# A change to a kernel

A Trainium2 kernel in raw Bass. Each change is traced through the code before it is run; then its result is given, and at the end why.

## The inputs

From the reference program:

~~~python
kernel_name = 'mk_audio_tower_d2_tok_audfeat512_r4_de65a2'
~~~

The reference program's inputs, by name, type and shape:

~~~text
x: float32 [32, 256, 7]
L0_tok_W: float32 [128, 4680]
L0_tok_b: float32 [128]
L0_attn_Wq: float32 [128, 128]
L0_attn_bq: float32 [128]
L0_attn_Wk: float32 [128, 128]
L0_attn_bk: float32 [128]
L0_ffn_Wr: float32 [128, 8]
L0_ffn_br: float32 [8]
L0_ffn_W1: float32 [8, 128, 512]
L0_ffn_b1: float32 [8, 512]
L0_ffn_W2: float32 [8, 512, 128]
L0_ffn_b2: float32 [8, 128]
L1_attn_Wq: float32 [128, 128]
L1_attn_bq: float32 [128]
L1_attn_Wk: float32 [128, 128]
L1_attn_bk: float32 [128]
L1_attn_Wv: float32 [128, 128]
L1_attn_bv: float32 [128]
L1_attn_Wo: float32 [128, 128]
L1_attn_bo: float32 [128]
L1_attn_rel_k: float32 [137, 16]
L1_attn_rel_v: float32 [137, 16]
L1_ffn_gate_w: float32 [64, 128]
L1_ffn_w1: float32 [64, 128, 64]
L1_ffn_w3: float32 [64, 128, 64]
L1_ffn_w2: float32 [64, 64, 128]
L1_ffn_sw1: float32 [128, 128]
L1_ffn_sw3: float32 [128, 128]
L1_ffn_sw2: float32 [128, 128]
~~~

## The kernel

This version passes the check below. Parts that the changes do not touch are left out, as marked.

~~~python
import concourse.bass as bass
from concourse import mybir
from contextlib import ExitStack
import numpy as np
FP32 = mybir.dt.float32
FP32R = mybir.dt.float32r
BF16 = mybir.dt.bfloat16
U32 = mybir.dt.uint32
I32 = mybir.dt.int32
ALU = mybir.AluOpType
ACT = mybir.ActivationFunctionType
AX = mybir.AxisListType
P = 128
B, T, CIN, D = 32, 256, 7, 128
# ... lines 15 to 20 left out
class Bench:
# ... lines 22 to 31 left out
    def sb(self, name, shape, dt=FP32):
        return self.stack.enter_context(self.nc.sbuf_tensor(f"{self.stage}_{name}", shape, dt))
    def ps(self, name, shape, dt=FP32):
        return self.stack.enter_context(self.nc.psum_tensor(f"{self.stage}_{name}", shape, dt))
    def sem(self, name):
        self.sems.append(self.nc.alloc_semaphore(f"{self.stage}_{name}"))
        return self.sems[-1]
# ... lines 39 to 41 left out
        self.sb = {name: bench.sb(name, shape) for name, (shape, _) in tensors.items()}
# ... lines 43 to 48 left out
    def __init__(self, eng, sem, base=0):
        self.eng, self.sem, self.n = eng, sem, base
# ... lines 51 to 86 left out
    after, upto, ident = K["after"], K["upto"], K["ident"]
# ... lines 88 to 90 left out
        x1 = m.sb("x1", [P, 2, B * CIN])
# ... lines 92 to 110 left out
        bias = m.sb("bias", [P, D])
# ... lines 112 to 121 left out
        x_in, w_in, zeroed = m.sem("x_in"), m.sem("w_in"), m.sem("zeroed")
        vec, v_ready, e1_ready = m.sem("vec"), m.sem("v_ready"), m.sem("e1_ready")
# ... lines 124 to 364 left out
                def accumulate(b, s, first=False):
                    if s == 0:
                        pe.wait_ge(r2v_rest, b + 1)
                    if not first:
                        pe.wait_ge(feat_rest, 2 * b - 1 + s)
                    to = a3_ps[:, s].rearrange("p j c -> p (j c)")
                    for k in range(2):
                        if s == 1:
                            nc.tensor.matmul(to, after_r[:, P:T], r2v_p[k][:, 0, :], start=(k == 0), stop=False)
                        last = nc.tensor.matmul(to, after_r[:, 0:P], r2v_p[k][:, s, :],
                                                start=(k == 0 and s == 0), stop=(k == 1))
                    last.then_inc(acc_ready, 1)
# ... lines 377 to 477 left out
        vec, var_ready, std_ready = m.sem("vec"), m.sem("var_ready"), m.sem("std_ready")
# ... lines 479 to 506 left out
    return nc.scalar.activation(out, one_tile(h, n), ACT.Identity, bias=one_column(shift, n), scale=one_column(rstd, n))
# ... lines 508 to 510 left out
E1N, HID1, CAP, TOPK1 = 64, 64, 256, 2
SLOTS1 = E1N * CAP
REGION = (NT + 1) * P
# ... lines 514 to 517 left out
ROW_AT, SHARE_AT = D, D + 1
# ... lines 519 to 522 left out
def fuzzy_attention(nc, K, h, mean, rstd, stats, weights, x_slots, no_token, tables, cleared, behind):
    ident = K["ident"]
    INV = 1.0 / 0.3
    U = 8
    CT = 2 * G
    N = NT // CT
    NB = 5
    wide, small = [P, CT, E0], [P, CT]
# ... lines 531 to 534 left out
        wq_sb, wk_sb, bq_sb, bk_sb, gate_sb, bias_sb = (weights.sb[n] for n in "wq wk bq bk gate gate_bias".split())
        x = ring("x", [P, 2, D], U)
        xT, qT, kT = (ring(n, [P, T]) for n in ("xT", "qT", "kT"))
# ... lines 538 to 543 left out
        logit_ps, count_ps = (out_ps[k][:, 0, D:D + CT * E0].rearrange("p (t e) -> p t e", e=E0) for k in range(2))
# ... lines 545 to 549 left out
        at = [m.sb(f"at_u{j}", small, U32) for j in range(NB)]
        logits, mask = m.sb("logits", wide), m.sb("mask", wide)
        onehot, first = ring("onehot", wide), ring("first", small)
        both = [m.sb(f"both{j}", wide, BF16) for j in range(2)]
        before, chunk_sum = m.sb("before", [P, E0]), m.sb("chunk_sum", [P, E0])
# ... lines 555 to 561 left out
        tick = m.sb("tick", [P, 1])
# ... lines 563 to 749 left out
                def read_turned(b):
                    act.wait_ge(turned, b + 1)
                    if b >= 2:
                        act.wait_ge(qk_done, b - 1)
                    nc.scalar.activation(xT[b % 2][:], turn_ps[:, 0, :], ACT.Copy).then_inc(xT_ready, 1)
# ... lines 755 to 843 left out
                def scores(b):
                    r = b % 2
                    pe.wait_ge(qk_ready, b + 1)
                    if b >= 2:
                        pe.wait_ge(e_ready, b - 1)
                    for s in range(2):
                        last = nc.tensor.matmul(score_ps[r][:, s, 0:L], qT[r][:, s * P:(s + 1) * P],
                                                kT[r][:, 0:L], start=True, stop=True)
                    last.then_inc(score_done, 1)
# ... lines 853 to 881 left out
                def route(c):
                    pe.wait_ge(yT_ready, 2 * c + 2)
                    pe.wait_ge(h_ready, min(G * c + 9, B))
                    if c >= 1:
                        pe.wait_ge(both_ready, c)
                    for t in range(CT):
                        last = nc.tensor.matmul(logit_ps[:, t, :], yT[t // G][:, t % G, :], gate_sb[:],
                                                start=True, stop=True)
                    last.then_inc(logit_done, 1)
                def count(c):
                    j = c % 2
                    pe.wait_ge(both_ready, c + 1)
                    pe.wait_ge(h_ready, min(G * c + 10, B))
                    if c >= 1:
                        pe.wait_ge(at_ready, c)
                    nc.tensor.matmul(count_ps, K["after_b"][:], both[j][:], start=True, stop=False,
                                     skip_group_check=True)
                    for t in range(CT - 1):
                        n = CT - 1 - t
                        nc.tensor.matmul(count_ps[:, t + 1:CT, :], K["ones_b"][:],
                                         both[j][:, t:t + 1, :].to_broadcast([P, n, E0]),
                                         start=False, stop=False, skip_group_check=True)
                    nc.tensor.matmul(count_ps, K["ones_b"][:], before_b[j][:].unsqueeze(1).to_broadcast(wide),
                                     start=False, stop=True, skip_group_check=True).then_inc(count_done, 1)
# ... lines 906 to 962 left out
def experts_top1(nc, K, x_slots, y0_rows, tile_expert, tile_at, loaded):
    ident = K["ident"]
# ... lines 965 to 967 left out
    with Bench(nc, "exp0") as m:
# ... lines 969 to 972 left out
        xT = [m.sb(f"xT{j}", [P, P]) for j in range(2)]
        hid = [m.sb(f"hid{j}", [P, HC, P]) for j in range(2)]
        y = [m.sb(f"y{j}", [P, D]) for j in range(U)]
        tick = m.sb("tick", [P, 1])
# ... lines 977 to 988 left out
        with nc.Block() as block:
# ... lines 990 to 1061 left out
            def _(act):
                def read_turned(i, j):
                    n = U * i + j
                    act.wait_ge(turned, n + 1)
                    if old(i, j, 2):
                        act.wait_ge(hid_done, n - 1)
                    nc.scalar.activation(xT[j % 2][:], turn_ps[j % 2][:, 0:P], ACT.Copy).then_inc(xT_ready, 1)
# ... lines 1069 to 1127 left out
RB = 2
# ... lines 1129 to 1135 stand in the diff
NBLK = T // BQ
UB = 4
NU = NBLK // UB
# ... lines 1139 to 1144 stand in the diff
def near_tiles(blk):
# ... lines 1146 to 1158 left out
def relative_attention(nc, K, h, mean, rstd, stats, o_rows, q_rows, weights, x1_slots, xT_rows, placed):
    SCALE = 1.0 / float(D) ** 0.5
    ident = K["ident"]
# ... lines 1162 to 1174 stand in the diff
        rv = m.sb("rv", [P, 2, NBLK // 2, QUAD * HD])
# ... lines 1176 to 1181 left out
        t_flat = t_ps[:].rearrange("p t n k -> p t (n k)")
        rv_ps, o_t = t_flat[:, 0, 0:UB * QUAD * HD].rearrange("p (n c) -> p n c", n=UB), t_flat[:, 1, 0:T]
        pa_bank, pb_bank = m.ps("pa", [P, 2 * T]), m.ps("pb", [P, 2 * T])
        pa, pb = pa_bank[:, 0:T], pb_bank[:, 0:T]
# ... lines 1186 to 1206 stand in the diff
        first_real, rank_b = m.sb("first_real", small, BF16), m.sb("rank_b", [P, E1N], BF16)
        onehot = [m.sb(f"onehot{k}", wide, BF16) for k in range(TOPK1)]
        both = [m.sb(f"both{j}", wide, BF16) for j in range(2)]
        before, before_b, chunk_sum = m.sb("before", [P, E1N]), m.sb("before_b", [P, E1N], BF16), m.sb("chunk_sum", [P, E1N])
        work = [m.sb(f"work{k}", wide) for k in range(TOPK1)]
# ... lines 1212 to 1235 stand in the diff
            return not isinstance(b, int) or 0 <= b < B
        def after(b, n):
            return not isinstance(b, int) or b >= n
# ... lines 1239 to 1243 left out
            tail()
# ... lines 1245 to 1269 stand in the diff
                        if c == 1 and after(b, 1):
# ... lines 1271 to 1276 left out
                    sp.dma_start(rv_tok[:, s, :].rearrange("q (h d) -> q h d", h=H), diagonal).then_inc(rv_in, 16)
                def keep_turned(b):
                    sp.wait_ge(route_read, b + 1)
                    sp.dma_start(xT_rows[:, b * T:(b + 1) * T], turned1[b % 2][:, 0:T]).then_inc(xt_out[b % 2], 16)
                def step(b, r):
                    if after(b, 1):
# ... lines 1283 to 1297 stand in the diff
                    sp.wait_ge(xt_out[j], 16 * B // 2)
            @block.tensor
            def _(pe):
                def turn_x(b):
                    pe.wait_ge(x_ready, b + 1)
                    if after(b, 1):
                        pe.wait_ge(v_ready, b)
# ... lines 1305 to 1310 left out
                def project_q(b):
                    pe.wait_ge(kl_ready, b + 1)
                    nc.tensor.matmul(pa, wq_sb[:], xT[:], start=True, stop=True).then_inc(q_done, 1)
                def project_v(b):
                    pe.wait_ge(q_ready, b + 1)
# ... lines 1316 to 1318 left out
                    last.then_inc(v_done, 1)
# ... lines 1320 to 1326 stand in the diff
                            nc.tensor.matmul(s_ps[u % 2][:, n, :],
                                             q_head[r][qk][:, 4 * blk:4 * blk + 4].rearrange("p c h i -> p (c h i)"),
                                             k_p[r][kk][:],
# ... lines 1330 to 1335 stand in the diff
                            for c in range(4):
# ... lines 1337 to 1343 stand in the diff
                def turn_e(b, u):
                    pe.wait_ge(e_ready, NU * b + u + 1)
                    if after(b, 1) or u > 0:
# ... lines 1347 to 1356 stand in the diff
                    last.then_inc(t_done, 1)
                def positions(b, u):
                    pe.wait_ge(eT_a, NU * b + u + 1)
                    pe.wait_ge(eT_v, NU * b + u + 1)
# ... lines 1361 to 1395 left out
                def turn_n(b, s):
                    pe.wait_ge(o_ready, 2 * b + s + 1)
                    nc.tensor.transpose(pb[:, 0:P], o_norm[:].rearrange("p h d -> p (h d)"), ident[:])\
                        .then_inc(oT_done, 1)
# ... lines 1400 to 1419 stand in the diff
                    nc.tensor.matmul(count_ps, K["after_b"][:], both[j][:], start=True, stop=False, skip_group_check=True)
                    for t in range(CT1 - 1):
                        n = CT1 - 1 - t
                        nc.tensor.matmul(count_ps[:, t + 1:CT1, :], K["ones_b"][:],
                                         both[j][:, t:t + 1, :].to_broadcast([P, n, E1N]),
                                         start=False, stop=False, skip_group_check=True)
# ... lines 1426 to 1439 stand in the diff
                        project_out(b - 1, 0)
                    if u == 1 and have(b + 2):
# ... lines 1442 to 1480 left out
                def tail():
                    pe.wait_ge(rv_read, NU * B)
# ... lines 1483 to 1485 left out
                    pe.wait_ge(h_ready, 4 * B - 2)
# ... lines 1487 to 1493 stand in the diff
            @block.scalar
            def _(act):
                def read_x(b):
                    act.wait_ge(xT_done, b + 1)
                    nc.scalar.activation(xT[:], pa, ACT.Copy).then_inc(xT_ready, 1)
                def read_k(b, r):
                    act.wait_ge(k_done, b + 1)
                    if after(b, 2):
                        act.wait_ge(s_done, NU * (b - 1))
                    nc.scalar.activation(k_p[r][0][:], pa, ACT.Identity, bias=bk_sb[:]).then_inc(kh_ready, 1)
# ... lines 1504 to 1512 stand in the diff
                        act.wait_ge(s_done, NU * (b - 1))
                    for k in pairs:
                        for odd in range(2):
                            last = nc.scalar.activation(of_head(q_head[r][0], k, odd), of_pair(qT, k), ACT.Copy,
                                                        scale=mask2[32 * k:32 * k + 32, odd:odd + 1])
                        last.then_inc(qh_ready, 1)
                def exps(b, u):
# ... lines 1520 to 1522 left out
                    for n in range(UB):
                        last = nc.scalar.activation(e[u % 2][:, n, 0:L], s_ps[u % 2][:, n, 0:L], ACT.Exp,
                                                    bias=neg_max[u % 2][:, n:n + 1])
# ... lines 1526 to 1548 left out
                def rows(b):
                    n, t0 = b // RB % NX1, 2 * (b % RB)
                    act.wait_ge(rstd_ready, b + 1)
                    if b // RB >= NX1:
                        act.wait_ge(sent[n], SENT1 * (b // RB // NX1))
                    for t in range(2):
                        last = nc.scalar.activation(x1[n][:, t0 + t, :, 0:D],
                                                    h[:, 2 * b + t, :].unsqueeze(1).to_broadcast([P, TOPK1, D]),
# ... lines 1557 to 1583 stand in the diff
                    if u == 2:
                        read_o(b, 0)
                    read_eT(b, u)
                    if u == 1 and have(b + 2):
                        read_x(b + 2)
# ... lines 1589 to 1595 stand in the diff
                    if u == 0:
                        route(b, u)
# ... lines 1598 to 1601 left out
                    if have(b + 2):
# ... lines 1603 to 1607 left out
                        if u == 3:
# ... lines 1609 to 1618 stand in the diff
                        round_queries(b, b, range(4))
                    exps(0, 0)
                def tail():
# ... lines 1622 to 1628 stand in the diff
            @block.gpsimd
            def _(pool):
# ... lines 1631 to 1636 stand in the diff
                    mean_e, m2_e, mean_o, m2_o = (stats[:, 2 * b:2 * b + 2, k] for k in (1, 2, 4, 5))
                    pool.wait_ge(stats_ready, 2 * b + 2)
                    if b >= 1:
                        pool.wait_ge(rstd_ready, b)
                    if b >= 2:
                        pool.wait_ge(rows_ready, b - 1)
# ... lines 1643 to 1651 left out
                    for k in range(3):
                        link(nc.gpsimd.tensor_tensor(newton[:], root[:], root[:], ALU.mult))
                        link(nc.gpsimd.tensor_tensor(newton[:], newton[:], var[:], ALU.mult))
                        link(nc.gpsimd.tensor_scalar(newton[:], newton[:], -0.5, 1.5, ALU.mult, ALU.add))
# ... lines 1656 to 1670 stand in the diff
                        pool.wait_ge(sent[n], SENT1 * (q // NX1))
                    pool.wait_ge(rows_ready, RB * q + RB)
                    pool.wait_ge(place_ready, q + 1)
# ... lines 1674 to 1689 left out
                def send(q):
                    n = q % NX1
                    pool.wait_ge(share_ready, q + 1)
                    link(nc.gpsimd.tensor_tensor(tick[:], tick[:], tick[:], ALU.mult))
                    for t in range(CT1):
                        for k in range(TOPK1):
                            nc.gpsimd.indirect_dma_start(
# ... lines 1697 to 1716 stand in the diff
            @block.vector
            def _(dve):
# ... lines 1719 to 1729 left out
                def queries_remainder(b, r, pairs):
                    for k in pairs:
                        dve.wait_ge(qh_ready, 4 * b + k + 1)
                        for odd in range(2):
                            last = nc.vector.scalar_tensor_tensor(
# ... lines 1735 to 1748 stand in the diff
                        dve.wait_ge(pv_done, 2 * b - 2)
# ... lines 1750 to 1784 left out
                def add_out(b, s):
# ... lines 1786 to 1792 left out
                    nc.vector.bn_stats(one_tile(stats, j), hb).then_inc(stats_ready, 1)
                link = Chain(dve, vec)
                rank = rank_b[:].unsqueeze(1).to_broadcast(wide)
# ... lines 1796 to 1809 stand in the diff
                                                   ALU.is_equal)
                def choose_first(q):
                    j = q % 2
                    dve.wait_ge(top_ready, RB * q + RB)
                    if q >= 2:
                        dve.wait_ge(share_ready, q - 1)
                    link(nc.vector.tensor_scalar(first[j][:].rearrange("p k t -> p t k"), top_at[j][:, :, 0:TOPK1],
                                                 -1.0, float(E1N), ALU.mult, ALU.add))
                    link(nc.vector.tensor_tensor(first_real[:], first[j][:], K["real"][:, CT1 * q:CT1 * q + CT1]
                                                 .unsqueeze(1).to_broadcast(small), ALU.mult))
                    link(equal(q, 0))
                def choose_second(q):
                    if q >= 1:
                        dve.wait_ge(before_ready, q)
                    if q >= 1:
                        dve.wait_ge(count_done, q)
                    nc.vector.tensor_copy(before_b[:], before[:])
                    link(equal(q, 1))
                    nc.vector.tensor_tensor(both[q % 2][:], onehot[0][:], onehot[1][:], ALU.add).then_inc(both_ready, 1)
                def weigh(q):
                    dve.wait_ge(count_done, q + 1)
                    for k in range(TOPK1):
                        last = nc.vector.tensor_tensor(work[k][:], onehot[k][:], count_ps, ALU.mult)
                    last.then_inc(work_ready, 1)
                def places(q):
                    dve.wait_ge(work_ready, q + 1)
                    if q >= 2:
                        dve.wait_ge(share_ready, q - 1)
                    for k in range(TOPK1):
# ... lines 1839 to 1871 stand in the diff
                        maxima(b1, u1)
                    read_eT(b, u)
                    if u == 0:
# ... lines 1875 to 1880 left out
                        if have(b + 1) and after(b, 1):
                            queries_remainder(b + 1, 1 - r, (2, 3))
# ... lines 1883 to 1891 stand in the diff
                        read_ot(b, 0)
                        if have(b + 2):
                            queries_remainder(b + 2, r, (0,))
                    if u == 3:
                        if have(b - 1):
                            add_out(b - 1, 1)
# ... lines 1898 to 1904 stand in the diff
                        nc.vector.memset(v[j][:, :, :, :, HD:VC], 1.0)
# ... lines 1906 to 1915 left out
# ... lines 1916 to 1937 stand in the diff
def experts_top2(nc, K, h, x1_slots, y1_rows, xT_rows, w13, w2, sw1, sw3, sw2):
    ident = K["ident"]
# ... lines 1940 to 1952 left out
    with Bench(nc, "exp1") as m:
# ... lines 1954 to 1957 left out
        xT = [m.sb(f"xT{j}", [P, 2, CAP]) for j in range(2)]
        gate, half, hid = ([m.sb(f"{name}{j}", [2 * HID1, CAP]) for j in range(2)] for name in ("gate", "half", "hid"))
        tick = m.sb("tick", [P, 1])
# ... lines 1961 to 1969 left out
        sw_in, s_up, s_gate_ready, s_half_ready, s_hid_ready, s_done, s_added = (m.sem(n) for n in (
# ... lines 1971 to 2087 left out
                def read_turned(i, j):
                    n = U * i + j
                    act.wait_ge(turned, n + 1)
                    if old(i, j, 2):
                        act.wait_ge(up_done, n - 1)
                    nc.scalar.activation(xT[j % 2][:], turn_ps[j % 2][:], ACT.Copy).then_inc(xT_ready, 1)
# ... lines 2094 to 2231 left out
def shape_tables():
    f = np.float32
    p, col = np.arange(P)[:, None], np.arange(T)[None, :]
    after = (col > p).astype(f)
# ... lines 2236 to 2241 left out
    inc = {
# ... lines 2243 to 2250 left out
        "region": np.tile(REGION * np.arange(E0 + 1), (P, 1)),
        "expert_no": np.tile(np.arange(E0 + 1), (P, 1)),
        "spill": spill.reshape(P, TOPK1 * NT),
        "pair_row": pair_row.reshape(P, TOPK1 * NT),
        "rank0": np.tile(np.arange(E0, 0, -1), (P, 1)),
        "rank1": np.tile(np.arange(E1N, 0, -1), (P, 1)),
# ... lines 2257 to 2263 stand in the diff
def layouts(a):
# ... lines 2265 to 2277 left out
    lay = {
# ... lines 2279 to 2292 left out
        "rel_vends": np.stack([np.tile(rel_v[0], H), np.tile(rel_v[2 * MAX_REL], H)]),
# ... lines 2294 to 2316 left out
def build(nc, t, w, out):
    in_bf16 = ("after_b", "ones_b")
    x_slots = nc.dram_tensor("x_slots", (SLOTS0 + NT, DX), FP32, kind="Internal").ap()
    x1_slots = nc.dram_tensor("x1_slots", (SLOTS1 + PAIRS, DX), FP32, kind="Internal").ap()
# ... lines 2321 to 2327 stand in the diff
        stats, mean, rstd = m.sb("stats", [P, NT, 6]), m.sb("mean", [P, NT]), m.sb("rstd", [P, NT])
        cleared, cleared1, placed = m.sem("cleared"), m.sem("cleared1"), m.sem("placed")
        K = {n: m.sb(f"k_{n}", list(a.shape), BF16 if n in in_bf16 else FP32) for n, a in t.items()}
# ... lines 2331 to 2355 left out
def kernel(**inputs):
# ... lines 2357 to 2361 left out
    def dram(name, a):
        arrays[name] = a
        return nc.dram_tensor(name, a.shape, mybir.dt.from_np(a.dtype), kind="ExternalInput").ap()
# ... lines 2365 to 2370 left out
~~~

## The check

Each version is built for the chip and then run in the instruction-level simulator with its race detector on. The run must end, and the outputs must be finite and agree with the reference within bounds. A version can fail by a data race, a semaphore race, a deadlock, NaN or inf, wrong values, a read of memory that it has not written, or a refusal by the build. The simulator fills memory that was never written with NaN and refuses most reads of bytes that still belong to an earlier tile. The race detector takes semaphore waits and drains, with what follows from them, as order. Queue order serves between TensorE's matmuls and transposes, except in the row-tile case below; on another engine it does not order a compute instruction's write after an earlier compute instruction's read, whatever the distance. It also counts as data races, when nothing orders them, two engines on one PSUM bank and 32-partition quadrant, reads included; two matmuls from different row tiles of one tiling mode into one bank and quadrant; and two Pool instructions in which different Q7 cores both read or both write the same 16 partitions, the cores being counted from each operand's start partition. A wait on an engine's compute instruction covers its earlier compute instructions. Most reads of SBUF or PSUM bytes last written under another tensor's name are refused, padding included.

## Change 1, to the kernel above

~~~diff
--- before.py
+++ after.py
@@ -1129,7 +1129,7 @@
 CT1 = 2 * RB
 NC1 = B // RB
 NX1 = 3
-LAG_X, LAG_TOP, LAG_COUNT, LAG_PLACE = 3, 4, 6, 7
+LAG_X, LAG_TOP, LAG_CHOOSE, LAG_COUNT = 2, 3, 4, 5
 H, HD, MAX_REL = 8, 16, 68
 QUAD = 4
 BQ = 4 * QUAD
@@ -1139,6 +1139,7 @@
 GQ = UB * BQ
 KOFF = T
 KWIN = 2 * T
+NQ = T // QUAD
 VWIN = P + T
 VC = 2 * HD
 ROW = 2048 + QUAD * HD
@@ -1162,13 +1163,12 @@
     with Bench(nc, "rel") as m:
         wq_sb, bq_sb, wk_sb, bk_sb, wv_sb, bv_sb, wo_sb, bo_sb, vends_sb, ktab, vtab = (
             weights.sb[n] for n in "wq bq wk bk wv bv wo bo value_ends key_table value_table".split())
-        x, xT, qT = m.sb("x", [P, 2, D]), m.sb("xT", [P, T]), m.sb("qT", [P, T])
+        x, xT, qT = m.sb("x", [P, 2, D]), m.sb("xT", [P, T]), m.sb("qT", [P, QUAD, NQ])
         bq_scaled = m.sb("bq_scaled", [P, 1])
         k_p = [[m.sb(f"k{r}_{k}", [P, T], FP32R) for k in "hl"] for r in range(2)]
         v = [m.sb(f"v{r}", [P, 2, 2, H, VC]) for r in range(2)]
         q_head = [[m.sb(f"q_head{r}_{k}", [P, T // QUAD, H, QUAD], FP32R) for k in "hl"] for r in range(2)]
-        q_rep = m.sb("q_rep", [P, H, T // 2])
-        q_pos = [m.sb(f"q_pos{r}", [P, T // (2 * QUAD), H, QUAD]) for r in range(2)]
+        q_pos = [m.sb(f"q_pos{r}", [P, H, QUAD, NQ]) for r in range(2)]
         e = [m.sb(f"e{j}", [P, UB, T]) for j in range(2)]
         neg_max = [m.sb(f"neg_max{j}", [P, UB]) for j in range(2)]
         eT = [m.sb(f"eT{s}", [P, 2, NBLK // 2, P]) for s in range(2)]
@@ -1186,21 +1186,22 @@
         o_ps = pb.rearrange("p (g q) -> p g q", g=2)
         o_of = o_t.rearrange("p (h c) -> p h c", h=H)
         (zeroed, ready, x_ready, xT_done, xT_ready, q_done, k_done, q_ready, kh_ready, kl_ready, qh_ready, ql_ready,
-         q_out, q_in, qp_ready, v_done, v_ready, s_done, max_ready, e_ready, t_done, eT_a, eT_v, pv_done,
+         q_out, v_done, v_ready, s_done, max_ready, e_ready, t_done, eT_a, eT_v, pv_done,
          rv_done, rv_read, rv_out, rv_in, o_read, ot_done, ot_read, rden_ready, sum_ready, o_ready, oT_done, oT_ready,
          out_done, h_ready) = (
              m.sem(n) for n in (
                  "zeroed ready x_ready xT_done xT_ready q_done k_done q_ready kh_ready kl_ready qh_ready ql_ready "
-                 "q_out q_in qp_ready v_done v_ready s_done max_ready e_ready t_done eT_a eT_v pv_done "
+                 "q_out v_done v_ready s_done max_ready e_ready t_done eT_a eT_v pv_done "
                  "rv_done rv_read rv_out rv_in o_read ot_done ot_read rden_ready sum_ready o_ready oT_done oT_ready "
                  "out_done h_ready").split())
-        mask2, mask4 = K["mask2"], K["mask4"]
+        mask2 = K["mask2"]
+        pos_in = [m.sem(f"pos_in{r}") for r in range(2)]
         gate_sb = weights.sb["gate"]
         wide, small = [P, CT1, E1N], [P, TOPK1, CT1]
         center, spread, var, root, newton = (m.sb(n, [P, 2]) for n in "center spread var root newton".split())
         rstd1, shift1 = ([m.sb(f"{n}{j}", [P, 2]) for j in range(2)] for n in ("rstd1_", "shift1_"))
         x1 = [m.sb(f"x1_{n}", [P, CT1, TOPK1, DX]) for n in range(NX1)]
-        turned1 = [m.sb(f"turned1_{j}", [P, T + 2 * E1N]) for j in range(2)]
+        turned1 = [m.sb(f"turned1_{j}", [P, T]) for j in range(2)]
         top = [m.sb(f"top{j}", [P, CT1, 8]) for j in range(2)]
         top_at = [m.sb(f"top_at{j}", [P, CT1, 8], U32) for j in range(2)]
         first = [m.sb(f"first{j}", small, BF16) for j in range(2)]
@@ -1212,24 +1213,20 @@
         place = [m.sb(f"place{j}", small) for j in range(2)]
         odds = [m.sb(f"odds{j}", small) for j in range(2)]
         valid, row, other, sig, share_of = (m.sb(n, small) for n in "valid row other sig share_of".split())
-        one_more, tick = m.sb("one_more", small), m.sb("tick", [P, 1])
+        tick = m.sb("tick", [P, 1])
         sums, over = m.sb("sums", [P, CT1]), m.sb("over", [P, CT1])
         at = [m.sb(f"at{n}", small, U32) for n in range(NX1)]
-        to_turn, logit_ps = t_flat[:, 1, 0:T], t_flat[:, 1, T:T + 2 * E1N].rearrange("p (t e) -> p t e", t=2)
-        count_ps = t_flat[:, 1, 0:CT1 * E1N].rearrange("p (t e) -> p t e", t=CT1)
-        (stats_ready, gp, rstd_ready, rows_ready, routed, route_read, top_ready, odds_ready, vec, both_ready, count_done,
-         work_ready, place_ready, before_ready, share_ready, one_ready,
-         sig_ready, sums_ready, over_ready) = (m.sem(n) for n in (
-             "stats_ready gp rstd_ready rows_ready routed route_read top_ready odds_ready vec both_ready count_done "
-             "work_ready place_ready before_ready share_ready one_ready "
-             "sig_ready sums_ready over_ready").split())
+        to_turn, logit_ps = t_flat[:, 1, 0:T], t_flat[:, 1, 0:2 * E1N].rearrange("p (t e) -> p t e", t=2)
+        count_ps = t_flat[:, 1, T:T + CT1 * E1N].rearrange("p (t e) -> p t e", t=CT1)
+        (stats_ready, gp, rstd_ready, rows_ready, rows_turned, route_read, logit_done, top_ready, odds_ready, vec, both_ready, count_done,
+         work_ready, place_ready, before_ready, share_ready, over_ready) = (m.sem(n) for n in (
+             "stats_ready gp rstd_ready rows_ready rows_turned route_read logit_done top_ready odds_ready vec both_ready count_done "
+             "work_ready place_ready before_ready share_ready over_ready").split())
         xt_out = [m.sem(f"xt_out{j}") for j in range(2)]
         sent = [m.sem(f"sent{n}") for n in range(NX1)]
         SENT1 = 16 * CT1 * TOPK1
         def chunk_at(bb, lag):
             return (bb - lag) // RB if bb >= lag and (bb - lag) % RB == 0 and (bb - lag) // RB < NC1 else None
-        def logits_of(b):
-            return turned1[(b + 1) % 2][:, T:T + 2 * E1N].rearrange("p (t e) -> p t e", t=2)
         def of_chunk(name, q):
             return K[name][:].rearrange("p (k n) -> p k n", k=TOPK1)[:, :, CT1 * q:CT1 * q + CT1]
         def have(b):
@@ -1245,25 +1242,25 @@
         def of_head(q, k, odd):
             return q[32 * k:32 * k + 32, :, 2 * k + odd, :]
         def of_pair(q, k):
-            return q[32 * k:32 * k + 32].rearrange("p (g i) -> p g i", i=QUAD)
+            return q[32 * k:32 * k + 32].rearrange("p i g -> p g i")
         def ahead(b, u, n):
             return (b + (u + n) // NU, (u + n) % NU)
         with nc.Block() as block:
             @block.sync
             def _(sp):
-                def repeat_queries(b, r):
+                def spread_queries(b, r):
                     sp.wait_ge(q_ready, b + 1)
-                    for f in range(2):
-                        sp.dma_start(q_rows[r][:, f], qT[:].rearrange("p (u f t) -> p u f t", f=2, u=NU)[:, :, f])\
-                            .then_inc(q_out, 16)
-                    sp.wait_ge(q_out, 32 * b + 32)
-                    if after(b, 1):
-                        sp.wait_ge(qp_ready, b)
+                    if after(b, 2):
+                        sp.wait_ge(s_done, NU * (b - 1))
+                    sp.dma_start(q_rows[r], qT[:]).then_inc(q_out, 16)
+                    sp.wait_ge(q_out, 16 * b + 16)
+                    if b < 2:
+                        sp.wait_ge(zeroed, 3 * b + 3)
                     for f in range(2):
                         for i in range(QUAD):
                             at = 64 * f + HD * i
-                            sp.dma_start(q_rep[at:at + HD],
-                                         q_rows[r][:, f].rearrange("(h d) u t -> d h (u t)", d=HD)).then_inc(q_in, 16)
+                            sp.dma_start(q_pos[r][at:at + HD, :, i], q_rows[r][:, i].rearrange("(h d) g -> d h g", d=HD))\
+                                .then_inc(pos_in[r], 16)
                 def turn_rows(b, s):
                     sp.wait_ge(rv_read, NU * b + 2 * s + 2)
                     for c in range(4):
@@ -1283,15 +1280,15 @@
                         turn_rows(b - 1, 1)
                     turn_rows(b, 0)
                     if have(b + 2):
-                        repeat_queries(b + 2, r)
-                    if b >= LAG_X:
-                        keep_turned(b - LAG_X)
-                repeat_queries(0, 0)
-                repeat_queries(1, 1)
+                        spread_queries(b + 2, r)
+                    if b > LAG_X:
+                        keep_turned(b - LAG_X - 1)
+                spread_queries(0, 0)
+                spread_queries(1, 1)
                 for b in range(B):
                     step(b, b % 2)
                 turn_rows(B - 1, 1)
-                for b in range(B - LAG_X, B):
+                for b in range(B - LAG_X - 1, B):
                     keep_turned(b)
                 sp.wait_ge(rv_in, 16 * 2 * B)
                 for j in range(2):
@@ -1320,7 +1317,6 @@
                 def content(b, u, r):
                     if u == 0:
                         pe.wait_ge(ql_ready, 4 * b + 4)
-                        pe.wait_ge(qp_ready, b + 1)
                     for n in range(UB):
                         blk = UB * u + n
                         for qk, kk in THREE:
@@ -1330,6 +1326,8 @@
                                              start=((qk, kk) == (0, 0) and n % 2 == 0), stop=False,
                                              skip_group_check=True)
                 def position_scores(b, u, r):
+                    if u == 0:
+                        pe.wait_ge(pos_in[r], 16 * 2 * QUAD * (b // 2 + 1))
                     for k in range(2):
                         for f in range(2):
                             n = 2 * f + k
@@ -1337,7 +1335,7 @@
                                 off = KOFF - BQ * (UB * u + n) - QUAD * c
                                 last = nc.tensor.matmul(
                                     s_ps[u % 2][32 * c:32 * c + 32, n, 0:L],
-                                    q_pos[r][64 * f:64 * f + 64, 8 * u + 4 * k + c].rearrange("p h i -> p (h i)"),
+                                    q_pos[r][64 * f:64 * f + 64, :, :, 4 * (UB * u + n) + c].rearrange("p h i -> p (h i)"),
                                     ktab[64 * f:64 * f + 64, off:off + L], start=False, stop=True,
                                     skip_group_check=True)
                     last.then_inc(s_done, 1)
@@ -1347,10 +1345,12 @@
                         pe.wait_ge(rv_read, NU * b + u)
                     if u % 2 == 1 and (u > 1 or after(b, 1)):
                         pe.wait_ge(ot_read, 2 * b + u // 2)
-                    if u == 2 and b >= LAG_X:
-                        pe.wait_ge(route_read, b - LAG_X + 1)
-                    if u == 0 and chunk_at(b - 1, LAG_COUNT) is not None:
-                        pe.wait_ge(work_ready, chunk_at(b - 1, LAG_COUNT) + 1)
+                    if u == 0 and b > LAG_X:
+                        pe.wait_ge(route_read, b - LAG_X)
+                    if u == 2 and b >= LAG_TOP:
+                        pe.wait_ge(top_ready, b - LAG_TOP + 1)
+                    if u == 2 and chunk_at(b, LAG_COUNT) is not None:
+                        pe.wait_ge(work_ready, chunk_at(b, LAG_COUNT) + 1)
                     for t in range(2):
                         for n in range(UB):
                             last = nc.tensor.transpose(t_ps[:, t, n, :], e[u % 2][:, n, t * P:(t + 1) * P], ident[:])
@@ -1400,20 +1400,22 @@
                 def project_out(b, s):
                     pe.wait_ge(oT_ready, 2 * b + s + 1)
                     nc.tensor.matmul(pb[:, P:2 * P], oT[:], wo_sb[:], start=True, stop=True).then_inc(out_done, 1)
-                def route_rows(b):
-                    if b < B:
-                        pe.wait_ge(rows_ready, b + 1)
+                def turn_x1(b):
+                    pe.wait_ge(rows_ready, b + 1)
                     if b >= 1:
-                        pe.wait_ge(route_read, b)
-                    if b < B:
-                        for t in range(2):
-                            last = nc.tensor.transpose(to_turn[:, t * P:(t + 1) * P],
-                                                       x1[b // RB % NX1][:, 2 * (b % RB) + t, 0, 0:D], ident[:])
-                    if b >= 1:
-                        for t in range(2):
-                            last = nc.tensor.matmul(logit_ps[:, t, :], turned1[(b - 1) % 2][:, t * P:(t + 1) * P],
-                                                    gate_sb[:], start=True, stop=True, skip_group_check=True)
-                    last.then_inc(routed, 1)
+                        pe.wait_ge(top_ready, b)
+                    if b + LAG_X >= LAG_COUNT:
+                        pe.wait_ge(work_ready, (b + LAG_X - LAG_COUNT) // RB + 1)
+                    for t in range(2):
+                        last = nc.tensor.transpose(to_turn[:, t * P:(t + 1) * P],
+                                                   x1[b // RB % NX1][:, 2 * (b % RB) + t, 0, 0:D], ident[:])
+                    last.then_inc(rows_turned, 1)
+                def logits(b):
+                    pe.wait_ge(route_read, b + 1)
+                    for t in range(2):
+                        last = nc.tensor.matmul(logit_ps[:, t, :], turned1[b % 2][:, t * P:(t + 1) * P],
+                                                gate_sb[:], start=True, stop=True, skip_group_check=True)
+                    last.then_inc(logit_done, 1)
                 def count(q):
                     j = q % 2
                     pe.wait_ge(both_ready, q + 1)
@@ -1426,14 +1428,14 @@
                     nc.tensor.matmul(count_ps, K["ones_b"][:], before_b[:].unsqueeze(1).to_broadcast(wide),
                                      start=False, stop=True, skip_group_check=True).then_inc(count_done, 1)
                 def route(bb, u):
-                    if u == 1 and LAG_X <= bb <= B + LAG_X:
-                        if bb > B and chunk_at(bb - 1, LAG_COUNT) is not None:
-                            pe.wait_ge(work_ready, chunk_at(bb - 1, LAG_COUNT) + 1)
-                        route_rows(bb - LAG_X)
-                    if u == 3 and chunk_at(bb, LAG_COUNT) is not None:
-                        if bb >= B:
-                            pe.wait_ge(route_read, min(bb - LAG_X, B) + 1)
-                        count(chunk_at(bb, LAG_COUNT))
+                    if u == 1:
+                        if chunk_at(bb, LAG_COUNT) is not None:
+                            pe.wait_ge(route_read, min(bb - LAG_X, B))
+                            count(chunk_at(bb, LAG_COUNT))
+                        if LAG_TOP <= bb < B + LAG_TOP:
+                            logits(bb - LAG_TOP)
+                    if u == 3 and LAG_X <= bb < B + LAG_X:
+                        turn_x1(bb - LAG_X)
                 def slot(b, u, r):
                     turn_e(b, u)
                     if u == 1 and have(b - 1):
@@ -1487,7 +1489,7 @@
                     turn_n(B - 1, 1)
                     project_out(B - 1, 1)
                     pe.wait_ge(ot_read, 2 * B)
-                    for bb in range(B, B + LAG_PLACE + 1):
+                    for bb in range(B, B + LAG_COUNT):
                         for u in range(NU):
                             route(bb, u)
                 run(slot, head, tail)
@@ -1504,9 +1506,10 @@
                 def read_q(b):
                     act.wait_ge(q_done, b + 1)
                     if after(b, 1):
-                        act.wait_ge(q_out, 32 * b)
+                        act.wait_ge(q_out, 16 * b)
                         act.wait_ge(ql_ready, 4 * b)
-                    nc.scalar.activation(qT[:], pa, ACT.Identity, bias=bq_scaled[:], scale=SCALE).then_inc(q_ready, 1)
+                    nc.scalar.activation(qT[:], pa.rearrange("p (g i) -> p i g", i=QUAD), ACT.Identity, bias=bq_scaled[:],
+                                         scale=SCALE).then_inc(q_ready, 1)
                 def round_queries(b, r, pairs):
                     act.wait_ge(q_ready, b + 1)
                     if after(b, 2):
@@ -1557,27 +1560,24 @@
                                                     ACT.Identity, bias=shift1[b % 2][:, t:t + 1],
                                                     scale=rstd1[b % 2][:, t:t + 1])
                     last.then_inc(rows_ready, 1)
-                def read_route(b):
-                    act.wait_ge(routed, b + 1)
+                def read_turned(b):
+                    act.wait_ge(rows_turned, b + 1)
                     if b >= 2:
                         act.wait_ge(xt_out[b % 2], 16 * (b // 2))
-                    if b >= 3:
-                        act.wait_ge(top_ready, b - 2)
-                    lo, hi = (0 if b < B else T), (T + 2 * E1N if b else T)
-                    nc.scalar.activation(turned1[b % 2][:, lo:hi], t_flat[:, 1, lo:hi], ACT.Copy).then_inc(route_read, 1)
+                    nc.scalar.activation(turned1[b % 2][:], to_turn, ACT.Copy).then_inc(route_read, 1)
                 def read_odds(q):
                     act.wait_ge(top_ready, RB * q + RB)
                     if q >= 2:
-                        act.wait_ge(share_ready, q - 1)
+                        act.wait_ge(over_ready, q - 1)
                     nc.scalar.activation(odds[q % 2][:], top[q % 2][:, :, 0:TOPK1].rearrange("p t k -> p k t"), ACT.Exp,
                                          scale=-1.0).then_inc(odds_ready, 1)
                 def route(bb, u):
-                    if u == 0 and LAG_X <= bb < B + LAG_X:
+                    if u == 1 and LAG_X <= bb < B + LAG_X:
                         rows(bb - LAG_X)
                     if u == 0 and chunk_at(bb, LAG_COUNT) is not None:
                         read_odds(chunk_at(bb, LAG_COUNT))
-                    if u == 1 and LAG_X <= bb <= B + LAG_X:
-                        read_route(bb - LAG_X)
+                    if u == 3 and LAG_X <= bb < B + LAG_X:
+                        read_turned(bb - LAG_X)
                 def slot(b, u, r):
                     if u == 0 and have(b - 1):
                         read_o(b - 1, 1)
@@ -1589,7 +1589,7 @@
                     b1, u1 = ahead(b, u, 1)
                     if have(b1):
                         exps(b1, u1)
-                    if u == 1:
+                    if u == 3:
                         route(b, u)
                     if u == 0 and have(b - 1):
                         read_n(b - 1, 0)
@@ -1609,10 +1609,12 @@
                             round_queries(b + 2, r, (1, 2, 3))
                     if u % 2 == 0:
                         read_rv(b, u)
+                    if u == 1:
+                        route(b, u)
                 def head():
                     act.wait_ge(ready, 3)
-                    act.wait_ge(zeroed, 4)
                     for b in range(2):
+                        act.wait_ge(zeroed, 3 * b + 2)
                         read_x(b)
                         read_k(b, b)
                         read_q(b)
@@ -1622,7 +1624,7 @@
                     read_o(B - 1, 1)
                     read_n(B - 1, 0)
                     read_n(B - 1, 1)
-                    for bb in range(B, B + LAG_PLACE + 1):
+                    for bb in range(B, B + LAG_COUNT):
                         for u in range(NU):
                             route(bb, u)
                 run(slot, head, tail)
@@ -1631,6 +1633,7 @@
                 for r in range(2):
                     for k in range(2):
                         nc.gpsimd.memset(q_head[r][k][:].bitcast(FP32), 0.0).then_inc(zeroed, 1)
+                    nc.gpsimd.memset(q_pos[r][:], 0.0).then_inc(zeroed, 1)
                 link = Chain(pool, gp)
                 def factors(b):
                     j = b % 2
@@ -1656,15 +1659,6 @@
                         link(nc.gpsimd.tensor_tensor(root[:] if k < 2 else rstd1[j][:], root[:], newton[:], ALU.mult))
                     link(nc.gpsimd.tensor_tensor(center[:], center[:], rstd1[j][:], ALU.mult))
                     nc.gpsimd.tensor_scalar(shift1[j][:], center[:], -0.5, None, ALU.mult).then_inc(rstd_ready, 1)
-                def add_one(q):
-                    pool.wait_ge(odds_ready, q + 1)
-                    if q >= 1:
-                        pool.wait_ge(sig_ready, q)
-                    nc.gpsimd.tensor_scalar(one_more[:], odds[q % 2][:], 1.0, None, ALU.add).then_inc(one_ready, 1)
-                def sum_scores(q):
-                    pool.wait_ge(sig_ready, q + 1)
-                    link(nc.gpsimd.tensor_tensor(sums[:], sig[:, 0], sig[:, 1], ALU.add))
-                    nc.gpsimd.tensor_scalar(sums[:], sums[:], 1e-20, None, ALU.add).then_inc(sums_ready, 1)
                 def locate(q):
                     n, tiles = q % NX1, slice(CT1 * q, CT1 * q + CT1)
                     if q >= NX1:
@@ -1697,20 +1691,15 @@
                                 x1_slots[:], bass.IndirectOffsetOnAxis(ap=at[n][:, k, t:t + 1], axis=0),
                                 x1[n][:, t, k, :], None).then_inc(sent[n], 16)
                 def route(q):
-                    sum_scores(q)
                     locate(q)
                     send(q)
                 link(nc.gpsimd.memset(tick[:], 0.0))
                 pool.wait_ge(placed, 16)
                 for b in range(B):
-                    q = chunk_at(b, LAG_COUNT - 1)
-                    if q is not None:
-                        add_one(q)
+                    if chunk_at(b, LAG_CHOOSE) is not None:
+                        route(chunk_at(b, LAG_CHOOSE))
                     factors(b)
-                    if q is not None:
-                        route(q)
-                for q in range(NC1 - LAG_COUNT // RB + 1, NC1):
-                    add_one(q)
+                for q in range(NC1 - LAG_CHOOSE // RB, NC1):
                     route(q)
                 for n in range(NX1):
                     pool.wait_ge(sent[n], SENT1 * len(range(n, NC1, NX1)))
@@ -1735,14 +1724,6 @@
                                 of_head(q_head[r][1], k, odd), of_pair(qT, k), mask2[32 * k:32 * k + 32, odd:odd + 1],
                                 of_head(q_head[r][0], k, odd).bitcast(FP32), ALU.mult, ALU.subtract)
                         last.then_inc(ql_ready, 1)
-                def position_queries(b, r):
-                    dve.wait_ge(q_in, 16 * 2 * QUAD * (b + 1))
-                    if after(b, 2):
-                        dve.wait_ge(s_done, NU * (b - 1))
-                    nc.vector.tensor_tensor(
-                        q_pos[r][:], q_rep[:].rearrange("p h (g i) -> p g h i", i=QUAD),
-                        mask4[:].unsqueeze(1).unsqueeze(1).to_broadcast([P, T // (2 * QUAD), H, QUAD]),
-                        ALU.mult).then_inc(qp_ready, 1)
                 def read_v(b, r):
                     dve.wait_ge(v_done, b + 1)
                     if after(b, 2):
@@ -1796,14 +1777,14 @@
                 def best(b):
                     q, t0 = b // RB, 2 * (b % RB)
                     j = q % 2
-                    dve.wait_ge(route_read, b + 2)
+                    dve.wait_ge(logit_done, b + 1)
                     if q >= 2:
                         dve.wait_ge(odds_ready, q - 1)
                     for t in range(2):
-                        last = nc.vector.max(top[j][:, t0 + t], logits_of(b)[:, t])
+                        last = nc.vector.max(top[j][:, t0 + t], logit_ps[:, t])
                     link(last)
                     for t in range(2):
-                        last = nc.vector.max_index(top_at[j][:, t0 + t], top[j][:, t0 + t], logits_of(b)[:, t])
+                        last = nc.vector.max_index(top_at[j][:, t0 + t], top[j][:, t0 + t], logit_ps[:, t])
                     last.then_inc(top_ready, 1)
                 def equal(q, k):
                     return nc.vector.tensor_tensor(onehot[k][:], rank, first_real[:, k].unsqueeze(2).to_broadcast(wide),
@@ -1839,33 +1820,34 @@
                         last = nc.vector.tensor_reduce(place[q % 2][:, k], work[k][:], AX.X, ALU.add)
                     last.then_inc(place_ready, 1)
                 def scores(q):
-                    dve.wait_ge(one_ready, q + 1)
+                    dve.wait_ge(odds_ready, q + 1)
                     if q >= 1:
                         dve.wait_ge(share_ready, q)
-                    nc.vector.reciprocal(sig[:], one_more[:]).then_inc(sig_ready, 1)
-                def over_sums(q):
-                    dve.wait_ge(sums_ready, q + 1)
+                    link(nc.vector.tensor_scalar(sig[:], odds[q % 2][:], 1.0, None, ALU.add))
+                    link(nc.vector.reciprocal(sig[:], sig[:]))
+                    link(nc.vector.tensor_tensor(sums[:], sig[:, 0], sig[:, 1], ALU.add))
+                    link(nc.vector.tensor_scalar(sums[:], sums[:], 1e-20, None, ALU.add))
                     nc.vector.reciprocal(over[:], sums[:]).then_inc(over_ready, 1)
                 def accumulate(q):
                     link(nc.vector.tensor_reduce(chunk_sum[:], both[q % 2][:].rearrange("p t e -> p e t"), AX.X, ALU.add))
                     nc.vector.tensor_tensor(before[:], before[:], chunk_sum[:], ALU.add).then_inc(before_ready, 1)
                 def route(bb, u):
-                    if u == 2:
+                    if u == 1:
                         if LAG_TOP <= bb < B + LAG_TOP:
                             best(bb - LAG_TOP)
                         if chunk_at(bb, LAG_COUNT) is not None:
-                            choose_second(chunk_at(bb, LAG_COUNT))
-                        if chunk_at(bb, LAG_PLACE) is not None:
-                            places(chunk_at(bb, LAG_PLACE))
-                            over_sums(chunk_at(bb, LAG_PLACE))
+                            weigh(chunk_at(bb, LAG_COUNT))
+                    if u == 2:
+                        if chunk_at(bb, LAG_CHOOSE) is not None:
+                            choose_first(chunk_at(bb, LAG_CHOOSE))
+                        if chunk_at(bb, LAG_COUNT) is not None:
+                            places(chunk_at(bb, LAG_COUNT))
+                            scores(chunk_at(bb, LAG_COUNT))
                     if u == 3:
-                        if chunk_at(bb, LAG_PLACE) is not None:
-                            accumulate(chunk_at(bb, LAG_PLACE))
-                        if chunk_at(bb, LAG_COUNT - 1) is not None:
-                            choose_first(chunk_at(bb, LAG_COUNT - 1))
+                        if chunk_at(bb, LAG_CHOOSE) is not None:
+                            choose_second(chunk_at(bb, LAG_CHOOSE))
                         if chunk_at(bb, LAG_COUNT) is not None:
-                            scores(chunk_at(bb, LAG_COUNT))
-                            weigh(chunk_at(bb, LAG_COUNT))
+                            accumulate(chunk_at(bb, LAG_COUNT))
                 def slot(b, u, r):
                     b1, u1 = ahead(b, u, 1)
                     if have(b1):
@@ -1883,9 +1865,9 @@
                     if u == 1:
                         if have(b - 1):
                             add_out(b - 1, 0)
+                        route(b, u)
+                        if have(b - 1):
                             combine(b - 1, 1)
-                        if have(b + 1) and after(b, 1):
-                            position_queries(b + 1, 1 - r)
                     if u == 2:
                         if have(b + 2):
                             keys_remainder(b + 2, r)
@@ -1898,7 +1880,8 @@
                         combine(b, 0)
                         if have(b + 2):
                             queries_remainder(b + 2, r, (1,))
-                    route(b, u)
+                    if u >= 2:
+                        route(b, u)
                 def head():
                     for j in range(2):
                         nc.vector.memset(e[j][:, :, L:T], 0.0)
@@ -1916,22 +1899,19 @@
                     nc.vector.tensor_tensor(vends_sb[:], vends_sb[:], bv_sb[:].unsqueeze(1).to_broadcast([P, 2, D]),
                                             ALU.add).then_inc(ready, 1)
                     dve.wait_ge(ready, 3)
-                    dve.wait_ge(zeroed, 4)
                     for b in range(2):
                         read_x(b)
                         keys_remainder(b, b)
                         queries_remainder(b, b, range(4))
                         if b == 0:
                             read_v(0, 0)
-                    position_queries(0, 0)
-                    position_queries(1, 1)
                     maxima(0, 0)
                 def tail():
                     read_ot(B - 1, 1)
                     add_out(B - 1, 0)
                     combine(B - 1, 1)
                     add_out(B - 1, 1)
-                    for bb in range(B, B + LAG_PLACE + 1):
+                    for bb in range(B, B + LAG_COUNT):
                         for u in range(NU):
                             route(bb, u)
                 run(slot, head, tail)
@@ -2257,7 +2237,6 @@
         "multiples": np.tile(P * np.arange(NT), (P, 1)),
         "tile_no": np.tile(np.arange(ST0), (P, 1)),
         "mask2": p // HD % 2 == np.arange(2),
-        "mask4": p // HD % QUAD == np.arange(QUAD),
         "low_part": -np.stack([low_of >= LOWS, low_of >= 3 * P // 4], 1).astype(f),
     }
     return {n: np.ascontiguousarray(a, dtype=f) for n, a in inc.items()}
@@ -2321,7 +2300,7 @@
     y0_rows = nc.dram_tensor("y0_rows", (ROWS0 + PADS0, D), FP32, kind="Internal").ap()
     y1_rows = nc.dram_tensor("y1_rows", (PAIRS + SLOTS1, D), FP32, kind="Internal").ap()
     o_rows = [nc.dram_tensor(f"o_rows{r}", (160, ROW), FP32, kind="Internal").ap() for r in range(2)]
-    q_rows = [nc.dram_tensor(f"q_rows{r}", (P, 2, NU, T // (2 * NU)), FP32, kind="Internal").ap() for r in range(2)]
+    q_rows = [nc.dram_tensor(f"q_rows{r}", (P, QUAD, NQ), FP32, kind="Internal").ap() for r in range(2)]
     xT_rows = nc.dram_tensor("xT_rows", (P, NT * P), FP32, kind="Internal").ap()
     with Bench(nc, "all") as m:
         h = m.sb("h", [P, NT, D])
~~~

### Trace

**1. Inventory, in diff order.**
- Lags become X=2, TOP=3, CHOOSE=4, COUNT=5; `NQ`=64.
- `qT` becomes [P,4,64]. `q_rep` goes. `q_pos` becomes [P,8,4,64].
- Semaphores `q_in`, `qp_ready`, `routed`, `one_ready`, `sig_ready` and `sums_ready` go; `pos_in[2]`, `rows_turned` and `logit_done` come.
- `turned1` shrinks to T columns. Logits sit in bank t=1, columns 0:128; counts in 256:512.
- SP: `spread_queries` replaces `repeat_queries`; `keep_turned` runs one step later.
- PE: `pos_in` wait, new waits in `turn_e`, `route_rows` split into `turn_x1` and `logits`.
- ACT: permuted `read_q`, `read_turned`, changed route slots.
- Pool: `q_pos` memsets; `add_one` and `sum_scores` go.
- DVE: `best` reads PSUM, `scores` does the sums, routing slots move.
- `mask4` goes; `q_rows` is reshaped.

**2. Query layout.** ACT writes `qT` through `"p (g i) -> p i g"`, so `qT[p,i,g]` is token 4g+i. `of_pair` gives [32,64,4], matching `of_head`. The eight DMAs fill partitions 64f+16i..+15 at slot i with [16,8,64]; everything else stays zero, as `mask4` arranged. Block UB*u+n covers 16 tokens, hence groups 4*(UB*u+n)+c, the new matmul index. The last is 4*15+3=63, in range. The view `p (h i)` merges, since h steps 256 and i steps 64. The values match the old ones.

**3. Is `q_pos` safe on both sides?** Pool increments `zeroed` to 1, 2 (`q_head[0]`), 3 (`q_pos[0]`), 4, 5, 6. ACT waits 2 then 5; SP waits 3 then 6. DVE lost its wait of 4, but `queries_remainder` waits `qh_ready`, which follows ACT's wait. For b=2, SP waits `s_done` ≥ 4, all scores of block 0. Those followed PE's `pos_in[0]` ≥ 128 = 8×16, so the old reads of `q_rows[0]` had also landed. For b=31, PE waits 128*16=2048, the sixteenth use. `q_out` has one DMA in flight, each followed by a wait of 16*b+16. A mixed-increment wait does not arise.

**4. Does SP stall anything?** `step(b)` waits `rv_read` 4b+2, then `s_done` 4(b+1), then `keep_turned(b-3)` on `route_read` b-2. The next `turn_rows(b,1)` needs `rv_read` 4b+4, which comes later than those scores anyway. `read_turned(b-3)` sits at (b-1,3). The loop ends with row 28; the remainder is range(29,32). `read_turned(b)` needs 16*(b//2), the number of earlier stores of that parity. No cycle is visible.

**5. Bank t=1, a middle trip, b=7.** PE at (7,1) runs `count(1)` (7-5=2) and `logits(4)`. DVE at (7,1) runs `best(4)` after `logit_done` 5, then `weigh(1)` after `count_done` 2. Since `best` comes first, DVE touches the bank only after both PE writers finished. `turn_e(7,2)` waits `top_ready` 5 and `work_ready` 2. At (7,3), `turn_x1(5)` writes; `turn_e(8,0)` waits `route_read` 6. First trip: `turn_x1(0)` at (2,3), and `turn_e(3,0)` waits 1. The o_t users lie between `turn_e(b,2)` and `turn_e(b,3)`, and between `turn_e(b,0)` and `turn_e(b+1,1)`, because of the `ot_read` waits. Routes fall outside those intervals.

**6. Has_written bits.** `count` starts with `start=True` and finishes its group before `logits` starts, so the later `start` clears only spent bits. The Trainium skill's PSUM page says such a clear removes bits, not data, so the counts survive for `weigh`.

**7. The tail: does turn_x1(29) at (31,3) meet the last o_t?** No `turn_e` follows it. The o_t writer's waits are left out. By its name, `o_read` comes from ACT's `read_o(B-1,1)`, which ACT issues after `read_turned(29)`; a wait there covers it. Then `ot_read` 2B precedes routing. bb=32: `logits(29)` waits 30, `turn_x1(30)` waits `top_ready` 30 and `work_ready` 14. bb=33: `count(14)` waits `route_read` 31, then `logits(30)`. bb=35: `count(15)` waits `both_ready` 16, set after `best(31)` in DVE order. The range 32..36 covers all.

**8. Chunk buffers.** `choose_first(q)` is at 2q+4, after `best(2q+1)` at (2q+4,1). `onehot` is rewritten after `places(q-1)` waited `work_ready` q. `before_b` waits `count_done` q. `work` is rewritten after the link in `accumulate(q-1)`, which follows `places`. `both` reaches `accumulate` through `count_done`. `odds` reuse waits `over_ready` q-1, the end of `scores(q-2)`. `place` waits `share_ready` q-1. `scores` chains each same-engine dependency through `link`, and `share_ready` q guards `sig` and `over` against Pool.

**9. Does Pool still wait for `sig`?** The old wait was `sig_ready` in `sum_scores`. The body of `locate` is partly left out. `over` is consumed there, so `over_ready` is waited there, and it comes after `sig`. An earlier unguarded read of `sig` alone cannot be excluded from the printed lines.

**10. Cycles across engines.** Pool at b runs `route(q)` with 2q+4=b, needing `places(q)` at (b+1,2); `factors(b)` needs stats at (b+1,3); `rows(b)` wants it at (b+2,1). Ordered. `turn_x1(b)` at (b+2,3) follows `rows(b)`. `count` at (b,1) needs only choices from (b-1,3). DVE places `best` after `add_out(b-1,0)` and before `combine(b-1,1)`. A cycle would need PE to wait for that combine before its route in slot 1; the PE slot body is left out, and `project_out(b-1,0)` is the printed item there. ACT's mid-slot `read_turned` at u=3 likewise depends on unseen PE order.

**11. Legality and tails.** `max` and `max_index` take one PSUM input, the logits, with the maxima in SBUF. Pool's remaining chunks are range(14,16), after 13 at b=30. `q_rep` and `turned1` give back 5 KiB against 8 KiB added, so growth is small.

**12. Weighing.** No printed fault survives. The riskiest new access is DVE's direct PSUM read in `best`, closed by `pe.wait_ge(top_ready, b - LAG_TOP + 1)` in `turn_e` and `pe.wait_ge(top_ready, b)` in `turn_x1`. The remaining doubts are a slot-order deadlock and the tail's o_t write, both in unseen lines. The forecast is that the version should pass.

Verdict before the run: it passes the check (chance of passing: 75 in 100).

### Result

The version passed the check.

## Why change 1 passed

A near version failed with a data race:

~~~text
PsumBankConflict: PSUM bank conflict (core 0): DVE READ(rel_t_ps) and the earlier PE WRITE(rel_t_ps) both use PSUM bank 5, partitions 0-31, and nothing orders them: the earlier instruction is PE instruction #5460 and engine DVE is only synchronized with PE instructions through #5455.
Prior Instruction I-15560 :  PE Matmult out=[dt.float32@rel_t_ps_set+768:[[1024, 128], [1, 256]]] in=[dt.bfloat16@rel_before_b_set:[[64, 128], [0, 4], [1, 64]], dt.bfloat16@all_k_ones_b_set:[[128, 128], [1, 128]]] start_tensor_calc=False stop_tensor_calc=True tile_size=(128, 128) tile_position=(0, 0)  update:S[rel_count_done]++1
[cut]
~~~

From that version to this one:

~~~diff
--- before.py
+++ after.py
@@ -1430,8 +1430,9 @@
                 def route(bb, u):
                     if u == 1:
+                        if chunk_at(bb, LAG_COUNT) is not None:
+                            pe.wait_ge(route_read, min(bb - LAG_X, B))
+                            count(chunk_at(bb, LAG_COUNT))
                         if LAG_TOP <= bb < B + LAG_TOP:
                             logits(bb - LAG_TOP)
-                        if chunk_at(bb, LAG_COUNT) is not None:
-                            count(chunk_at(bb, LAG_COUNT))
                     if u == 3 and LAG_X <= bb < B + LAG_X:
                         turn_x1(bb - LAG_X)
~~~

The fragile place is PSUM bank t=1, which holds the logits in columns 0:128 and the counts in 256:512. `best` now reads logits straight from it, and `dve.wait_ge(logit_done, b + 1)` is its only wait on a semaphore that PE raises.

PE runs `count(...)` first and `logits(...)` second. By the check's rule that a wait on an engine's compute instruction covers its earlier compute instructions, `logit_done` therefore covers the count matmuls too. `weigh` then waits `count_done`. The next PE writers wait `top_ready` and `work_ready` in `turn_e(b, 2)`. Count's own `pe.wait_ge(route_read, min(bb - LAG_X, B))` puts ACT's read of `to_turn` before it.

The near version issued `logits` first. Its message names a DVE read of `rel_t_ps` against count's last matmul, #5460, with DVE synchronized only through #5455. A count is five matmuls, so #5455 is likely the last logits matmul and the read is likely `best`. Disjoint columns do not help: the Trainium skill's PSUM page makes bank and 32-partition quadrant the unit of collision, reads included, and the checker counts the same.

In the old kernel `best` read the SBUF copy in `turned1` after `route_read`, so this bank was not involved.

On a chip. No chip run of this version is shown, and a pass in the simulator leaves that open.

The trace in hindsight. The forecast was right. Step 5 decided it: with `count(1)` issued before `logits(4)`, `best(4)` waiting for `logit_done` 5 has both PE writers behind it.

Step 10 is false in "`count` at (b,1) needs only choices from (b-1,3)": it also waits `route_read`, for instance 5 at bb=7, which ACT's `read_turned(4)` supplies at (6,3). No cycle follows from that.

Step 1 is false in "`keep_turned` runs one step later": `LAG_X` fell from 3 to 2 while the call became `keep_turned(b - LAG_X - 1)`, so step b stores row b-3 before and after.

Step 5's second o_t interval, from `turn_e(b,0)` to `turn_e(b+1,1)`, is false: as written it contains the routes of trip b at u=1 and u=3. The `ot_read` wait of 2*b in `turn_e(b,1)` already closes the interval that opens at `turn_e(b,0)`, and the routes fall outside that shorter one.

Step 12 named the waits on later writers and left out the order of `count` and `logits`, though step 5 had it.

Steps 7, 9 and 10 rested on left-out lines: the o_t waits, the body of `locate` and PE's slot order. The pass settles these doubts for the simulator: no race on o_t or `sig` and no deadlock was reported.

To carry over. When a reader moves from an SBUF copy to a PSUM bank that two groups of matmuls share, check that each writer issued into that bank and quadrant is either covered by a wait the reader's engine has passed or itself waits for the reader, even if the columns are disjoint.
